# A change to a kernel

A Trainium2 kernel in raw Bass. Each change is traced through the code before it is run; then its result is given, and at the end why.

## The inputs

The reference program's inputs, by name, type and shape:

~~~text
x: float32 [12500, 128]
src: int32 [200000]
dst: int32 [200000]
edge_attr_64: float32 [200000, 64]
L0_gnn_W1: float32 [256, 128]
L0_gnn_b1: float32 [128]
L0_gnn_W2: float32 [128, 1]
L0_gnn_b2: float32 [1]
L0_gnn_Wl: float32 [128, 128]
L0_gnn_bl: float32 [128]
L1_gnn_W1: float32 [320, 128]
L1_gnn_b1: float32 [128]
L1_gnn_ln_g: float32 [128]
L1_gnn_ln_b: float32 [128]
L1_gnn_W2: float32 [128, 128]
L1_gnn_b2: float32 [128]
L1_gnn_gate_w: float32 [64, 1]
L1_gnn_gate_b: float32 [1]
L1_gnn_W_ih: float32 [384, 128]
L1_gnn_b_ih: float32 [384]
L1_gnn_W_hh: float32 [384, 128]
L1_gnn_b_hh: float32 [384]
~~~

## The kernel

This version passes the check below. Parts that the changes do not touch are left out, as marked.

~~~python
from contextlib import ExitStack, contextmanager
import concourse.bass as bass
from concourse import mybir
from concourse.alu_op_type import AluOpType as ALU
ACT = mybir.ActivationFunctionType
F32 = mybir.dt.float32
BF16 = mybir.dt.bfloat16
I32 = mybir.dt.int32
I16 = mybir.dt.int16
P = 128
N = 12500
E = 200000
D = 128
DE = 64
TILES = -(-N // P)
LASTROWS = N - (TILES - 1) * P
CHUNKS = -(-E // P)
BLOCKS = -(-(CHUNKS + TILES - 1) // P)
STEPS = BLOCKS * P
G = 8
R = 4
GROUPS = STEPS // G
BODIES = GROUPS // R
# ... lines 24 to 28 left out
LOW = (1 << 14) - 1
PAD = BASE | (LOW << 14)
assert N <= LOW and EP * EC == E and BODIES * R * G == STEPS and E % P == 64
# ... lines 32 to 39 left out
    def sem(name):
        held.append(nc.alloc_semaphore(name))
        return held[-1]
# ... lines 43 to 48 left out
def constants_stage(nc, s, ins):
    with nc.Block() as block:
# ... lines 51 to 58 left out
        def _(dve):
# ... lines 60 to 64 left out
            dve.tensor_scalar(s.minus_part[:, :], s.part_i[:, 0:1], -1.0, None, ALU.mult)
# ... lines 66 to 77 left out
            dve.tensor_scalar(s.sign[:, 1:8], s.bit[:, 0:7], -2.0, 1.0, ALU.mult, ALU.add)
# ... lines 79 to 81 left out
            dve.tensor_tensor(s.flip[:, 0:8], s.sign[:, 0:8], s.sign[:, 1:9], ALU.mult)
def weights_work(nc, s, ins, ctx, turn):
    sb = lambda name, shape, dt: ctx.enter_context(nc.sbuf_tensor(name, shape, dt))
    sem = s.sem
# ... lines 86 to 97 left out
    w_in, zeroed, chain = sem("weights_in"), sem("w_zeroed"), sem("w_chain")
# ... lines 99 to 103 left out
    def load(sp):
        w1 = ins["L1_gnn_W1"]
        sp.wait_ge(zeroed, 1)
# ... lines 107 to 138 left out
    def clear(dve):
        dve.memset(raw[:, 2:4, :], 0.0).then_inc(zeroed, 1)
        dve.memset(long[:, 3 * D:4 * D], 0.0)
    def centre(dve):
# ... lines 143 to 145 left out
        dve.tensor_scalar(mean[:, :], total[:, :], 1.0 / D, None, ALU.mult).then_inc(chain, 1)
# ... lines 147 to 151 left out
    def copy_turned(dve):
# ... lines 153 to 157 left out
        dve.tensor_tensor(u[:, :], u_ps[:, 0:1], b2[:, :], ALU.add).then_inc(copied, 1)
        dve.tensor_tensor(long[:, 4 * D:6 * D], bi[:, 0:2 * D], bh[:, 0:2 * D], ALU.add)
# ... lines 160 to 200 left out
    _, before, adds, _, left = sort_plan()[-1]
# ... lines 202 to 204 left out
def sort_on_vector(dve, keys, flip, sort_dve, sort_evac, beside={}):
# ... lines 206 to 209 left out
    for n, (e, before, adds, at, left) in enumerate(sort_plan()):
# ... lines 211 to 229 left out
        if e[0] == "flip":
            for q in range(4):
                dve.tensor_scalar(quarter(b, q), quarter(a, q), flip[:, e[1]:e[1] + 1], None,
                                  ALU.mult).then_inc(sort_dve, 1)
# ... lines 234 to 244 left out
    for e, before, adds, at, left in sort_plan():
# ... lines 246 to 257 left out
    for e, before, adds, at, left in sort_plan():
# ... lines 259 to 264 left out
def prepare_stage(nc, s, ins):
    with ExitStack() as ctx:
        sb = lambda name, shape, dt: ctx.enter_context(nc.sbuf_tensor(name, shape, dt))
        sem = s.sem
        keys = [sb("keys_even", [P, ROW], F32), sb("keys_odd", [P, ROW], F32)]
        src_i = sb("src_i", [P, EC], I32)
        dst_i = sb("dst_i", [P, EC], I32)
        dkey = sb("dkey", [P, EC], I32)
        dst_next = sb("dst_next", [P, EC], I32)
        padkey = sb("padkey", [P, P], I32)
# ... lines 275 to 279 left out
        turn = ctx.enter_context(nc.psum_tensor("turn", [P, 16, P], F32))
        xtp = ctx.enter_context(nc.psum_tensor("xtp", [P, 2, 4, P], F32))
        abp = ctx.enter_context(nc.psum_tensor("abp", [P, 2, 2, 2 * D], F32))
        load_weights, store_weights, turn_weights, fold_weights, clear_weights, beside = weights_work(
            nc, s, ins, ctx, turn)
# ... lines 285 to 293 left out
        with nc.Block() as block:
            @block.sync
            def _(sp):
# ... lines 297 to 306 left out
                def load_x(i):
# ... lines 308 to 312 left out
                    if full == 1:
                        sp.wait_ge(x_pad, 1)
                        sp.dma_start(xs[0:LASTROWS, i % 4, 1, :],
                                     ins["x"][(TILES - 1) * P:N, :]).then_inc(x_in[i % 4], 16)
# ... lines 317 to 319 left out
                sp.dma_start(s.bx[0:N, D:2 * D], ins["x"][:, :]).then_inc(x_copied, 16)
# ... lines 321 to 333 left out
                for i in range(NG):
# ... lines 335 to 338 left out
                    out = s.bx[2 * i * P:(2 * i + full) * P, 0:D].rearrange("(t p) d -> p t d", p=P)
                    sp.dma_start(out, ab[:, i % 4, 0:full, :]).then_inc(b_out[i % 4], 16)
                    if full == 1:
                        sp.dma_start(s.bx[(TILES - 1) * P:N, 0:D],
# ... lines 343 to 348 left out
                sp.dma_start(s.keys0.rearrange("(p c) e -> p (c e)", p=P),
                             keys[left].bitcast(I32)[:, :]).then_inc(keys_out, 16)
# ... lines 351 to 402 left out
            def _(dve):
                clear_weights(dve)
                dve.memset(dst_next[:, :], LOW)
                dve.memset(s.falls[:, :], 0.0).then_inc(next_clear, 1)
                dve.memset(padkey[:, :], PAD)
                dve.memset(keys[1].bitcast(I32)[:, EC:ROW], PAD)
                dve.memset(keys[0].bitcast(I32)[:, :], PAD).then_inc(sort_dve, 1)
# ... lines 410 to 421 left out
                dve.tensor_tensor(keys[0].bitcast(I32)[0:EP, 0:EC], src_i[0:EP, :], dst_i[0:EP, :],
# ... lines 423 to 426 left out
                dve.scalar_tensor_tensor(dst_next[0:EP, :], dst_next[0:EP, :], 0, dst_i[0:EP, :],
                                         ALU.add, ALU.is_lt, accum_out=s.falls[0:EP, :])
                sort_on_vector(dve, keys, s.flip, sort_dve, sort_evac, beside)
def regroup_stage(nc, s, ins):
    with ExitStack() as ctx:
        sb = lambda name, shape, dt: ctx.enter_context(nc.sbuf_tensor(name, shape, dt))
        sem = s.sem
        keys = [sb("by_tile_even", [P, ROW], F32), sb("by_tile_odd", [P, ROW], F32)]
        src_i, dst_i, number = (sb(n, [P, EC], I32) for n in ("src_again", "dst_again", "edge_number"))
        tile = sb("edge_tile", [P, EC], I32)
        edge, key, features = sb("edge_idx", [P, 1], I32), sb("edge_key_rows", [P, 1], I32), sb("ef_rows", [P, DE], F32)
        turn = ctx.enter_context(nc.psum_tensor("turn_again", [P, 16, P], F32))
        count = ctx.enter_context(nc.psum_tensor("falls_counted", [P, 512], F32))
# ... lines 440 to 448 left out
        with nc.Block() as block:
            @block.sync
            def _(sp):
                with sp.If(unsorted(sp, mybir.EngineType.SP)):
# ... lines 453 to 458 left out
                    sp.dma_start(s.order.rearrange("(p c) a -> p (c a)", p=P),
                                 keys[1 - left].bitcast(I32)[:, :]).then_inc(order_out, 16)
# ... lines 461 to 499 left out
            def _(dve):
                dve.wait_ge(counted, 1)
                dve.tensor_scalar(s.unsorted[:, :], count[0:1, 0:1], 1.0, None, ALU.min).then_inc(flag_made, 1)
                with dve.If(unsorted(dve, mybir.EngineType.DVE)):
                    dve.memset(keys[1].bitcast(I32)[:, EC:ROW], BASE | ((1 << 25) - 1))
                    dve.memset(keys[0].bitcast(I32)[:, :], BASE | ((1 << 25) - 1)).then_inc(sort_dve, 1)
# ... lines 506 to 511 left out
                    dve.tensor_tensor(keys[0].bitcast(I32)[0:EP, 0:EC], tile[0:EP, :], number[0:EP, :],
                                      ALU.bitwise_or).then_inc(sort_dve, 1)
                    dve.tensor_scalar(dst_i[0:EP, :], dst_i[0:EP, :], 14, BASE, ALU.logical_shift_left,
                                      ALU.bitwise_or).then_inc(keyed, 1)
                    dve.wait_ge(keyed, 2)
                    dve.tensor_tensor(dst_i[0:EP, :], dst_i[0:EP, :], src_i[0:EP, :],
                                      ALU.bitwise_or).then_inc(keyed, 2)
                    sort_on_vector(dve, keys, s.flip, sort_dve, sort_evac)
                    dve.wait_ge(sort_dve, done)
                    dve.tensor_scalar(keys[1 - left].bitcast(I32)[:, :],
                                      keys[left].bitcast(I32)[:, :], (1 << 18) - 1, None,
                                      ALU.bitwise_and).then_inc(sort_dve, 1)
def schedule_stage(nc, s):
    LAYERS = (0, 1)
    with ExitStack() as ctx:
        def sb(name, shape, dt):
            return [ctx.enter_context(nc.sbuf_tensor(f"{name}_{l}", shape, dt)) for l in LAYERS]
        def sem(name):
            return [s.sem(f"{name}_{l}") for l in LAYERS]
        lastkey, ends_i = sb("lastkey", [P, BLOCKS], I32), sb("ends_i", [P, BLOCKS], I32)
        ends, ended = sb("ends", [P, BLOCKS], F32), sb("ended", [P, BLOCKS, TILES], BF16)
        final = sb("final_step", [P, 1], F32)
        past = sb("past", [P, STEPS], BF16)
        chunk_of = sb("chunk_of", [P, BLOCKS], I32)
        rows = sb("rows", [P, BLOCKS, P], I32)
        stepkey, side = sb("stepkey", [P, STEPS], F32), sb("side", [P, STEPS], I32)
        crow = sb("crow", [1, STEPS], F32)
        tile_i, edge_i = sb("tile_i", [1, STEPS], I16), sb("edge_i", [1, STEPS], I16)
        columns = sb("columns_sb", [P, GROUPS, 2, G], I32)
        side_rows = ctx.enter_context(nc.sbuf_tensor("side_rows", [P, BLOCKS, P], I32))
        place_rows = sb("place_rows_sb", [P, BLOCKS, P], BF16)
        counted = ctx.enter_context(nc.psum_tensor("counted", [P, 4, 512], F32))
        few = [ctx.enter_context(nc.psum_tensor(f"few_{l}", [P, 512], F32)) for l in LAYERS]
        turned = ctx.enter_context(nc.psum_tensor("keys_turned", [P, 2, 4, P], F32))
        last_in, chain, ended_made, ended_counted = sem("last_in"), sem("chain"), sem("ended"), sem("ended_counted")
        past_made, listed_up, counted_up = sem("past_made"), sem("listed_up"), sem("counted_up")
# ... lines 548 to 554 stand in the diff
            @block.sync
            def _(sp):
                for l, keys in enumerate((s.keys0, s.keys1)):
                    view = keys[0:STEPS, :].rearrange("(p j) e -> p j e", j=BLOCKS)[:, :, P - 1:P]
                    with nc.allow_non_contiguous_dma(reason="one key of each chunk"):
                        sp.dma_start(lastkey[l][:, :].rearrange("p (j a) -> p j a", a=1), view).then_inc(last_in[l], 16)
                for l in LAYERS:
                    sp.wait_ge(tiles_made[l], 1)
                    sp.dma_start(s.tile_of[l][:, :], tile_i[l][:, :]).then_inc(stored[l], 16)
# ... lines 564 to 570 stand in the diff
                                 place_rows[l][:, :, :]).then_inc(stored[l], 16)
                for l in LAYERS:
                    sp.wait_ge(stored[l], 16 * (3 + l))
            @block.gpsimd
            def _(pool):
                for l, keys in enumerate((s.keys0, s.keys1)):
                    pool.wait_ge(chunk_made[l], 1)
                    for b in range(BLOCKS):
                        pool.indirect_dma_start(
                            out=rows[l][:, b, :], out_offset=None, in_=keys[:, :],
                            in_offset=bass.IndirectOffsetOnAxis(ap=chunk_of[l][:, b:b + 1], axis=0),
                        ).then_inc(rows_in[l], 16)
            @block.tensor
            def _(pe):
                for l in LAYERS:
                    pe.wait_ge(ended_made[l], 1)
                    for j in range(BLOCKS):
                        last = nc.tensor.matmul(few[l][0:TILES, 0:1], ended[l][:, j, :], s.ones_b[:, 0:1],
                                                start=(j == 0), stop=(j == BLOCKS - 1))
                    last.then_inc(ended_counted[l], 1)
                for l in LAYERS:
                    pe.wait_ge(past_made[l], 1)
                    for b in range(BLOCKS):
                        last = nc.tensor.matmul(few[l][:, b:b + 1], past[l][0:TILES, b * P:(b + 1) * P],
                                                s.ones_b[0:TILES, 0:1], start=True, stop=True)
                    last.then_inc(listed_up[l], 1)
                for l in LAYERS:
                    if l:
                        pe.wait_ge(made[0], 1 + len(widths))
                    for b, w in enumerate(widths):
                        last = nc.tensor.matmul(counted[:, b, 0:w], s.ones_b[0:TILES, :],
                                                past[l][0:TILES, b * 512:b * 512 + w], start=True, stop=True)
                    last.then_inc(counted_up[l], 1)
# ... lines 604 to 613 left out
            def _(dve):
                for l in LAYERS:
# ... lines 616 to 619 left out
                    dve.tensor_scalar(ends[l][:, :], ends_i[l][:, :], float(TILES - 1), None,
                                      ALU.min).then_inc(chain[l], 1)
                    dve.wait_ge(chain[l], 2)
                    for j in range(BLOCKS):
                        last = dve.tensor_scalar(ended[l][:, j, :], s.lane_f[:, 0:TILES], ends[l][:, j:j + 1], None,
                                                 ALU.is_ge)
                    last.then_inc(ended_made[l], 1)
                for l in LAYERS:
                    dve.wait_ge(ended_counted[l], 1)
                    dve.tensor_tensor(final[l][0:TILES, :], few[l][0:TILES, 0:1], s.part_f[0:TILES, 0:1],
                                      ALU.add).then_inc(chain[l], 1)
# ... lines 631 to 635 left out
                    dve.tensor_tensor(chunk_of[l][:, :], s.lane_step[:, :], few[l][:, 0:BLOCKS],
                                      ALU.subtract).then_inc(chunk_made[l], 1)
                for l in LAYERS:
                    dve.wait_ge(counted_up[l], 1)
                    for b, w in enumerate(widths):
                        cut = slice(b * 512, b * 512 + w)
                        last = dve.tensor_copy(tile_i[l][:, cut], counted[0:1, b, 0:w])
                        if l == 1:
                            dve.tensor_tensor(crow[l][:, cut], s.step_f[0:1, cut], counted[0:1, b, 0:w],
                                              ALU.subtract).then_inc(chain[l], 1)
                    last.then_inc(tiles_made[l], 1)
                    if l == 1:
                        dve.wait_ge(chain[l], 3 + len(widths))
                        dve.tensor_scalar(edge_i[l][:, :], crow[l][:, :], 2.0, float((E - P) // 64),
                                          ALU.mult, ALU.min).then_inc(tiles_made[l], 1)
                    for n, (b, e) in enumerate(quads):
                        n += l * len(quads)
                        dve.wait_ge(turned_up, n + 1)
                        dve.tensor_copy(stepkey[l][:, b * P:e * P],
                                        turned[:, n % 2].rearrange("p k e -> p (k e)")[:, 0:(e - b) * P]
                                        ).then_inc(evac, 1)
                    dve.wait_ge(evac, (l + 1) * len(quads))
                    dve.tensor_scalar(columns[l][:, :, 0, :],
                                      stepkey[l].bitcast(I32).rearrange("p (g k) -> p g k", k=G), LOW, None,
                                      ALU.bitwise_and).then_inc(made[l], 1)
                    dve.tensor_scalar(side[l][:, :], stepkey[l].bitcast(I32)[:, :], 14, LOW,
                                      ALU.logical_shift_right, ALU.bitwise_and).then_inc(chain[l], 1)
                    dve.wait_ge(chain[l], 4 + l * len(widths))
                    for b, w in enumerate(widths):
                        cut = slice(b * 512, b * 512 + w)
                        groups = slice(b * 512 // G, (b * 512 + w) // G)
                        last = dve.scalar_tensor_tensor(
                            columns[l].bitcast(F32)[:, groups, 1, :],
# ... lines 669 to 674 stand in the diff
                    dve.tensor_scalar(side_rows[:, :, :], rows[l][:, :, :], 14, LOW,
                                      ALU.logical_shift_right, ALU.bitwise_and).then_inc(rows_made[l], 1)
                    dve.wait_ge(rows_made[l], 1)
                    tile = few[l][:, 0:BLOCKS].rearrange("p (b a) -> p b a", a=1).to_broadcast([P, BLOCKS, P])
                    dve.scalar_tensor_tensor(place_rows[l][:, :, :], tile, -float(P), side_rows[:, :, :],
                                             ALU.mult, ALU.add).then_inc(rows_made[l], 1)
def loop_groups(engine, steps, lead):
    for q in range(R):
        steps(q, q, 0)
    with engine.Fori(1, BODIES) as o:
        for q in range(R):
            steps(o * R + q, q, o)
    for q in range(lead):
        steps(GROUPS + q, q, BODIES)
def has(g, back):
    return not isinstance(g, int) or 0 <= g - back < GROUPS
def used(g, n):
    return not isinstance(g, int) or g >= n
def edge_stage0(nc, s, ins):
    W = D + 1
    with ExitStack() as ctx:
        sb = lambda name, shape, dt: ctx.enter_context(nc.sbuf_tensor(name, shape, dt))
        ps = lambda name, shape, dt: ctx.enter_context(nc.psum_tensor(name, shape, dt))
        sem = s.sem
        cols = [sb(f"cols{q}", [P, 2, G], I32) for q in range(R)]
        spread = [sb(f"spread{q}", [P, G * P], BF16) for q in range(R)]
        bx = [sb(f"bxrows{q}", [P, G, 2 * D + 1], F32) for q in range(R)]
        hotT = [sb(f"hotT{i}", [P, G * P], F32) for i in range(2)]
        hotw = [sb(f"hotw{i}", [P, G, P], F32) for i in range(2)]
        h = sb("h", [P, G, D], F32)
        off, off_made = sb("off", [P, G * P], F32), sem("off_made")
        logit = sb("logit", [P, 2, G], F32)
        sig = sb("sig", [P, 2, G], F32)
# ... lines 708 to 713 left out
        w_in, zeroed, steps_in = sem("w2_in"), sem("zeroed"), sem("steps_in")
# ... lines 715 to 722 left out
        acc = s.acc
        with nc.Block() as block:
            @block.sync
            def _(sp):
                def load_cols(g, q):
                    sp.dma_start(cols[q][:, :, :].rearrange("p a k -> p (a k)"),
                                 s.columns[0].rearrange("p g a k -> p (g a k)")[:, bass.ds(g * (2 * G), 2 * G)]
                                 ).then_inc(cols_in[q], 16)
                def load_spread(g, q):
                    row = s.place_rows[0].rearrange("s e -> (s e)").rearrange("(a n) -> a n", a=1)
                    sp.dma_start(spread[q][:, :], row[:, bass.ds(g * (G * P), G * P)].to_broadcast([P, G * P])
                                 ).then_inc(spread_in[q], 16)
                for q in range(R):
                    load_cols(q, q)
                sp.dma_start(tile_of[:, :], s.tile_of[0][:, :]).then_inc(steps_in, 16)
                for q in range(R):
                    load_spread(q, q)
                with nc.allow_non_contiguous_dma(reason="a row for every partition"):
                    sp.dma_start(w2[:, :], ins["L0_gnn_W2"].rearrange("d a -> a d").to_broadcast([P, D])
                                 ).then_inc(w_in, 16)
                    sp.dma_start(b2[:, :], ins["L0_gnn_b2"].rearrange("(a d) -> a d", a=1).to_broadcast([P, 1])
                                 ).then_inc(w_in, 16)
                with sp.Fori(1, BODIES) as o:
                    for q in range(R):
                        sp.wait_ge(hotT_made, (o - 1) * R + q + 1)
                        sp.sem_inc(sp_go, 1)
                        load_spread(o * R + q, q)
                        sp.wait_ge(hotw_made, (o - 1) * (2 * R) + 2 * q + 2)
                        sp.sem_inc(sp_go, 1)
                        sp.wait_ge(rows_in[q], o * (16 * G))
                        sp.sem_inc(sp_go, 1)
                        load_cols(o * R + q, q)
# ... lines 755 to 767 stand in the diff
                with pool.Fori(1, BODIES) as o:
                    for q in range(R):
                        pool.wait_ge(cols_in[q], o * 16 + 16)
                        pool.wait_ge(scattered, (o - 1) * (2 * R) + 2 * q + 2)
                        pool.sem_inc(issue, 1)
# ... lines 773 to 779 stand in the diff
                        par = q % 2
                        tiles = load_values(nc, mybir.EngineType.PE, tile_of[0:1, bass.ds(g * G, G)], TILES - 1)
                        pe.wait_ge(hotT_made, g + 1)
                        for half in range(2):
                            if used(g, 1):
                                pe.wait_ge(pre_used, g * 2 + half - 1)
                            for k in range(4 * half, 4 * half + 4):
                                last = nc.tensor.matmul(pre[:, k, :], hotT[par][:, k * P:(k + 1) * P],
                                                        s.near[:, bass.ds(tiles[k], 1), :], start=True, stop=True)
                            last.then_inc(pre_made, 1)
                    if has(g, 1):
                        v = (q - 1) % R
                        for half in range(2):
                            pe.wait_ge(hotw_made, g * 2 + half - 1)
                            if used(g, 2):
                                pe.wait_ge(added, g * G + 4 * half - 12)
                            for k in range(4 * half, 4 * half + 4):
                                last = nc.tensor.matmul(out[:, k // 2, k % 2, 0:W], hotw[v % 2][:, k, :],
                                                        bx[v][:, k, D:D + W], start=True, stop=True)
                            last.then_inc(scattered, 1)
                loop_groups(pe, steps, 1)
# ... lines 801 to 807 stand in the diff
                        act.wait_ge(spread_in[q], o * 16 + 16)
                        if used(g, 1):
                            act.wait_ge(hotT_made, g)
                        act.sem_inc(act_go, 1)
                        nc.scalar.activation(off[:, :], spread[q][:, :], ACT.Square,
                                             bias=s.minus_part[:, 0:1]).then_inc(off_made, 1)
                        act.wait_ge(off_made, g + 1)
                        if used(g, 2):
                            act.wait_ge(pre_made, g * 2 - 2)
                        act.sem_inc(act_go, 1)
                        nc.scalar.activation(hotT[par][:, :], off[:, :], ACT.Relu, bias=s.one[:, 0:1],
                                             scale=-1.0).then_inc(hotT_made, 1)
                    if has(g, 1):
                        act.wait_ge(dotted, g)
                        if used(g, 3):
                            act.wait_ge(mask_made, g - 2)
                        act.sem_inc(act_go, 1)
                        nc.scalar.activation(sig[:, other, :], logit[:, other, :], ACT.Sigmoid,
                                             bias=b2[:, 0:1]).then_inc(sig_made, 1)
                        act.wait_ge(sig_made, g)
                        if used(g, 3):
                            act.wait_ge(hotw_made, g * 2 - 4)
                        act.sem_inc(act_go, 1)
                        nc.scalar.activation(mask[:, other, :], sig[:, other, :], ACT.Identity,
                                             bias=tiny[:, 0:1]).then_inc(mask_made, 1)
                loop_groups(act, steps, 1)
            @block.vector
            def _(dve):
                dve.memset(tiny[:, :], 1e-30)
# ... lines 837 to 843 stand in the diff
                        v = (q - 1) % R
                        dve.wait_ge(rows_in[v], o * (16 * G) + (0 if q == 0 else 16 * G))
                        if used(g, 2):
                            dve.wait_ge(dotted, g - 1)
                        for half in range(2):
                            dve.wait_ge(pre_made, g * 2 + half - 1)
                            cut = slice(4 * half, 4 * half + 4)
                            dve.tensor_tensor(h[:, cut, :], pre[:, cut, :], bx[v][:, cut, 0:D],
                                              ALU.add).then_inc(pre_used, 1)
                        if used(g, 3):
                            dve.wait_ge(sig_made, g - 2)
                        for half in range(2):
                            dve.wait_ge(pre_used, g * 2 + half - 1)
                            for k in range(4 * half, 4 * half + 4):
                                last = dve.scalar_tensor_tensor(h[:, k, :], h[:, k, :], 0.0, w2[:, :], ALU.max,
                                                                ALU.mult, accum_out=logit[:, other, k:k + 1])
                        last.then_inc(dotted, 1)
                    if has(g, 2):
                        tiles = load_values(nc, mybir.EngineType.DVE, tile_of[0:1, bass.ds((g - 2) * G, G)], TILES - 1)
                    if has(g, 1):
                        dve.wait_ge(mask_made, g)
                    for k in range(G):
                        if has(g, 2):
                            if k % 4 == 0:
                                dve.wait_ge(scattered, g * 2 + k // 4 - 3)
                            if used(g, 3) or k:
                                dve.wait_ge(added, g * G - 2 * G + k)
                            there = acc[:, bass.ds(tiles[k], 1), 0:W]
                            dve.tensor_tensor(there, there, out[:, k // 2, k % 2:k % 2 + 1, 0:W],
                                              ALU.add).then_inc(added, 1)
                        if has(g, 1):
                            last = dve.scalar_tensor_tensor(hotw[other][:, k, :], s.lane[:, :],
                                                            cols[v].bitcast(F32)[:, 1, k:k + 1],
                                                            mask[:, other, k:k + 1].to_broadcast([P, P]),
                                                            ALU.is_equal, ALU.mult)
# ... lines 879 to 896 left out
def node_stage0(nc, s, ins):
    U = 4
    LEAD, FIRST = 8, 12
    with ExitStack() as ctx:
        sb = lambda name, shape, dt: ctx.enter_context(nc.sbuf_tensor(name, shape, dt))
        ps = lambda name, shape: ctx.enter_context(nc.psum_tensor(name, shape, F32))
        sem = s.sem
# ... lines 904 to 926 left out
        with nc.Block() as block:
            @block.sync
            def _(sp):
# ... lines 930 to 933 left out
                def move(i, store, table, tile, done):
                    if isinstance(i, int) and i == PAIRS - 1:
                        a = table[2 * i * P:(2 * i + 1) * P, :].rearrange("(t p) d -> p t d", p=P)
                        b = table[(TILES - 1) * P:N, :]
# ... lines 938 to 1056 left out
            def _(dve):
                sums = acc[:, :, D]
                dve.memset(eps[:, :], 1e-5)
                dve.tensor_scalar(half[:, :], sums, 0.0, 0.5, ALU.is_gt, ALU.mult).then_inc(chain, 1)
                dve.tensor_scalar(den[:, :], sums, 1e-9, None, ALU.add).then_inc(chain, 1)
                dve.wait_ge(chain, 2)
                dve.reciprocal(has[:, :], den[:, :]).then_inc(chain, 1)
                dve.tensor_scalar(kx[:, :], half[:, :], -1.0, 1.0, ALU.mult, ALU.add)
                dve.wait_ge(chain, 3)
                dve.tensor_tensor(ka[:, :], half[:, :], has[:, :], ALU.mult).then_inc(factors, 1)
                dve.wait_ge(factors, 1)
                def steps(i, u, o):
                    if runs(i, 2):
# ... lines 1070 to 1073 left out
                        dve.scalar_tensor_tensor(y[v][:, :, :].rearrange("p t d -> p (t d)"),
                                                 y_ps[:, v % 2, 0:2 * D], 0.0,
                                                 x[v][:, :, :].rearrange("p t d -> p (t d)"),
                                                 ALU.max, ALU.add).then_inc(y_sum, 1)
# ... lines 1078 to 1087 left out
                    if runs(i, 3):
# ... lines 1089 to 1093 left out
                        for t in range(2):
                            last = dve.tensor_scalar(x1[v][:, t, :], y[v][:, t, :], mv[v][:, t, 0:1],
                                                     rstd[v][:, t:t + 1], ALU.subtract, ALU.mult)
# ... lines 1097 to 1104 left out
                    if runs(i, 0):
# ... lines 1106 to 1110 left out
                        for t in range(2):
                            last = dve.scalar_tensor_tensor(mixed[u][:, t, :], x[u][:, t, :],
                                                            kx[:, bass.ds(i * 2 + t, 1)], scaled[u][:, t, :],
                                                            ALU.mult, ALU.add)
                        last.then_inc(mixed_made, 1)
                run_pairs(dve, steps, LEAD, FIRST)
def edge_stage1(nc, s, ins):
    W = D + 1
    with ExitStack() as ctx:
        sb = lambda name, shape, dt: ctx.enter_context(nc.sbuf_tensor(name, shape, dt))
        ps = lambda name, shape, dt: ctx.enter_context(nc.psum_tensor(name, shape, dt))
        sem = s.sem
        step_rows = sb("step_rows1", [2, STEPS], I16)
        tile_of, edge_of = step_rows[0:1, :], step_rows[1:2, :]
        cols = [sb(f"cols1_{q}", [P, 2, G], I32) for q in range(R)]
        spread = [sb(f"spread1_{q}", [P, G * P], BF16) for q in range(2)]
        crows = [sb(f"crows{q}", [P, G, W], F32) for q in range(R)]
# ... lines 1128 to 1130 left out
        w1e2 = sb("w1e2", [P, 2, W], F32)
        hotw = [sb(f"hotw1_{i}", [P, G, P], F32) for i in range(2)]
        h = [sb(f"h1_{i}", [P, G, W], F32) for i in range(2)]
        z = [sb(f"z{i}", [P, G, W], F32) for i in range(2)]
# ... lines 1135 to 1143 left out
        w_in, zeroed, steps_in, negated = sem("w1_in"), sem("zeroed1"), sem("steps1_in"), sem("negated")
# ... lines 1145 to 1156 left out
        slot = [(k // 3, (k % 3) * W) for k in range(G)]
        with nc.Block() as block:
            @block.sync
            def _(sp):
                def load_cols(g, q):
                    sp.dma_start(cols[q][:, :, :].rearrange("p a k -> p (a k)"),
                                 s.columns[1].rearrange("p g a k -> p (g a k)")[:, bass.ds(g * (2 * G), 2 * G)]
# ... lines 1164 to 1178 left out
                sp.wait_ge(zeroed, 1)
                for half in range(2):
                    there = slice(half * DE, (half + 1) * DE)
                    sp.dma_start(w1e2[there, half, 0:D], s.w1e[:, :]).then_inc(w_in, 16)
                    sp.dma_start(w1e2[there, half, D:W], ins["L1_gnn_gate_w"]).then_inc(w_in, 16)
                sp.wait_ge(steps_in, 32)
                def load_features(g, q, features):
                    edges = load_values(nc, mybir.EngineType.SP, edge_of[0:1, bass.ds(g * G, G)], (E - P) // 64)
                    for k in range(G):
                        sp.dma_start(ef[q][:, k, :],
                                     features[bass.ds(edges[k] * 64, P), :]).then_inc(ef_in[q], 16)
                def load_all(features):
                    for q in range(R):
                        load_features(q, q, features)
                    for q in range(2, R):
                        sp.wait_ge(hotT_made, q - 1)
                        load_spread(q, q)
                    with sp.Fori(1, BODIES) as o:
                        for q in range(R):
                            sp.wait_ge(ef_turned, (o - 1) * R + q + 1)
                            sp.sem_inc(sp_go, 1)
                            load_features(o * R + q, q, features)
                            sp.wait_ge(hotT_made, (o - 1) * R + q + 3)
                            sp.sem_inc(sp_go, 1)
                            load_spread(o * R + q, q)
                            sp.wait_ge(hotw_made, (o - 1) * (2 * R) + 2 * q + 2)
                            sp.sem_inc(sp_go, 1)
                            sp.wait_ge(rows_in[q], o * (16 * G))
                            sp.sem_inc(sp_go, 1)
                            load_cols(o * R + q, q)
                regrouped = load_values(nc, mybir.EngineType.SP, s.unsorted[0:1, 0:1], 1)[0]
                with sp.If(regrouped):
                    load_all(s.grouped_features)
                with sp.Else():
                    load_all(ins["edge_attr_64"])
            @block.gpsimd
            def _(pool):
                pool.wait_ge(zeroed, 1)
# ... lines 1217 to 1229 stand in the diff
                with pool.Fori(1, BODIES) as o:
                    for q in range(R):
                        pool.wait_ge(cols_in[q], o * 16 + 16)
                        pool.wait_ge(pre_used, (o - 1) * (2 * R) + 2 * q + 2)
                        pool.sem_inc(issue, 1)
                        gather(q)
            @block.tensor
            def _(pe):
                pe.wait_ge(steps_in, 32)
                pe.wait_ge(w_in, 16 * 7)
                pe.wait_ge(zeroed, R + 3)
                pe.wait_ge(added, 1)
                def steps(g, q, o):
                    if has(g, 0):
                        pe.wait_ge(ef_in[q], o * (16 * G) + 16 * G)
                        if used(g, 1):
                            pe.wait_ge(efT_made, g)
                        for k in range(G // 2):
                            last = nc.tensor.transpose(efT_ps[:, k, :],
                                                       ef[q][:, 2 * k:2 * k + 2, :].rearrange("p a d -> p (a d)"),
                                                       s.ident_f[:, :])
                        last.then_inc(ef_turned, 1)
                    if has(g, 1):
                        par = (q - 1) % 2
                        tiles = load_values(nc, mybir.EngineType.PE, tile_of[0:1, bass.ds((g - 1) * G, G)], TILES - 1)
                        pe.wait_ge(efT_made, g)
                        pe.wait_ge(hotT_made, g)
                        for half in range(2):
                            if used(g, 2):
                                pe.wait_ge(pre_used, g * 2 + half - 3)
                            for k in range(4 * half, 4 * half + 4):
                                nc.tensor.matmul(pre[:, k // 2, k % 2, 0:W], efT[par][:, k // 2, :],
# ... lines 1262 to 1265 left out
                    if has(g, 3):
                        par = (q - 3) % 2
                        for k in range(G):
# ... lines 1269 to 1274 left out
                            last = nc.tensor.matmul(out[:, bank, at:at + W], hotw[par][:, k, :], z[par][:, k, :],
# ... lines 1276 to 1328 left out
            def _(dve):
                dve.memset(w1e2[:, :, :], 0.0).then_inc(zeroed, 1)
                dve.memset(eps[:, :], 1e-5)
                dve.memset(acc[:, :, 0:W], 0.0).then_inc(added, 1)
                dve.wait_ge(w_in, 16 * 7)
                dve.wait_ge(steps_in, 32)
                dve.tensor_scalar(neg_b[:, :], neg_b[:, :], -1.0, None, ALU.mult).then_inc(negated, 1)
                dve.tensor_scalar(gb[:, :], gb[:, :], -1.0, None, ALU.mult).then_inc(negated, 1)
                dve.wait_ge(negated, 2)
                dve.wait_ge(zeroed, R + 3)
                spread_b = neg_b[:, :].rearrange("p (a d) -> p a d", a=1).to_broadcast([P, 4, D])
                def steps(g, q, o):
                    par, other = q % 2, 1 - q % 2
                    if has(g, 1):
# ... lines 1343 to 1348 left out
                        for half in range(2):
                            dve.wait_ge(pre_made, g * 2 + half - 1)
                            cut = slice(4 * half, 4 * half + 4)
                            dve.tensor_tensor(h[other][:, cut, :],
                                              pre.rearrange("p b t d -> p (b t) d")[:, cut, 0:W],
                                              crows[p1][:, cut, :], ALU.add).then_inc(pre_used, 1)
# ... lines 1355 to 1358 left out
                    for k in range(G):
                        if has(g, 2):
                            last = dve.scalar_tensor_tensor(z[par][:, k, 0:D], h[par][:, k, 0:D],
                                                            rstd[:, par, k:k + 1], ln_g[:, :], ALU.mult, ALU.mult)
                            if k % 4 == 3:
                                last.then_inc(scaled, 1)
                        if has(g, 3):
# ... lines 1366 to 1369 left out
                            place = acc[:, bass.ds(tiles[k], 1), 0:W]
                            dve.tensor_tensor(place, place, out[:, bank:bank + 1, at:at + W],
                                              ALU.add).then_inc(added, 1)
# ... lines 1373 to 1377 left out
                    if has(g, 2):
                        v = (q - 2) % R
                        dve.wait_ge(gates_made, g - 1)
                        for k in range(G):
                            last = dve.scalar_tensor_tensor(hotw[par][:, k, :], s.lane[:, :],
                                                            cols[v].bitcast(F32)[:, 1, k:k + 1],
                                                            gate[:, par, k:k + 1].to_broadcast([P, P]),
                                                            ALU.is_equal, ALU.mult)
                            if k % 4 == 3:
                                last.then_inc(hotw_made, 1)
                    if has(g, 1):
# ... lines 1389 to 1391 left out
                        dve.tensor_scalar(eg1[:, other, :], eg[:, other, :], 1.0, None, ALU.add).then_inc(eg1_made, 1)
# ... lines 1393 to 1395 left out
def node_stage1(nc, s, ins, result):
    with ExitStack() as ctx:
        sb = lambda name, shape, dt: ctx.enter_context(nc.sbuf_tensor(name, shape, dt))
        ps = lambda name, shape: ctx.enter_context(nc.psum_tensor(name, shape, F32))
        sem = s.sem
# ... lines 1401 to 1418 left out
        aug_ps = ctx.enter_context(nc.psum_tensor("aug_ps", [P, 2, 1024], BF16))
# ... lines 1420 to 1434 left out
        CHUNK = 14
# ... lines 1436 to 1439 left out
        with nc.Block() as block:
            @block.sync
            def _(sp):
# ... lines 1443 to 1447 left out
                def steps(i, u, o):
# ... lines 1449 to 1451 left out
                    if isinstance(i, int) and i == PAIRS - 1:
# ... lines 1453 to 1455 left out
                        sp.dma_start(x[u][0:LASTROWS, 1, :], s.x1[(TILES - 1) * P:N, :]).then_inc(x_in[u], 16)
# ... lines 1457 to 1466 left out
                sp.dma_start(result[(TILES - 1) * P:N, :], acc[0:LASTROWS, TILES - 1, 0:D]).then_inc(stored, 16)
# ... lines 1468 to 1522 left out
            def _(act):
# ... lines 1524 to 1549 left out
                with act.Fori(0, STORES) as c:
                    for t in range(ON_VECTOR, CHUNK):
                        place = acc[:, bass.ds(c * CHUNK + t, 1), 0:D]
                        last = nc.scalar.activation(place, place, ACT.Identity,
# ... lines 1554 to 1557 left out
            def _(dve):
# ... lines 1559 to 1572 left out
                def steps(i, u, o):
                    par, other = u % 2, 1 - u % 2
                    if runs(i, 4):
# ... lines 1576 to 1579 left out
                        dve.tensor_tensor(kept[par][:, :, :], xi[:, :, :], new[par][:, :, :],
                                          ALU.add).then_inc(kept_made, 1)
                    if runs(i, 3):
                        dve.wait_ge(gates, i - 2)
                        dve.wait_ge(n_made, i - 2)
                        dve.tensor_tensor(t1[other][:, :, :], rz[other][:, :, 0:D], n_ps[:, other, :, D:2 * D],
                                          ALU.mult).then_inc(t1_made, 1)
                    if runs(i, 4):
                        dve.wait_ge(diff_made, i - 3)
                        dve.tensor_tensor(diff[par][:, :, :], rz[par][:, :, D:2 * D], diff[par][:, :, :],
                                          ALU.mult).then_inc(zd_made, 1)
                    if runs(i, 3):
# ... lines 1592 to 1594 left out
                        dve.tensor_tensor(t2[other][:, :, :], t1[other][:, :, :], n_ps[:, other, :, 0:D],
                                          ALU.add).then_inc(t2_made, 1)
                    if runs(i, 4):
                        dve.wait_ge(zd_made, i - 3)
                        dve.tensor_tensor(acc[:, bass.ds((i - 4) * 2, 2), 0:D], kept[par][:, :, :],
                                          diff[par][:, :, :], ALU.add).then_inc(y_made, 1)
# ... lines 1601 to 1617 left out
                dve.tensor_tensor(shift[:, :], mv[:, :, 0], rstd[:, :], ALU.mult).then_inc(rstd_made, 1)
                dve.wait_ge(rstd_made, 2)
                dve.tensor_scalar(shift[:, :], shift[:, :], -1.0, None, ALU.mult).then_inc(rstd_made, 1)
                with dve.Fori(0, STORES) as c:
                    for t in range(ON_VECTOR):
                        place = acc[:, bass.ds(c * CHUNK + t, 1), 0:D]
                        last = dve.tensor_scalar(place, place, mv[:, bass.ds(c * CHUNK + t, 1), 0:1],
                                                 rstd[:, bass.ds(c * CHUNK + t, 1)], ALU.subtract, ALU.mult)
# ... lines 1626 to 1629 left out
def program(nc, ins, out):
    with ExitStack() as ctx:
        s = Shared()
        sb = lambda name, shape, dt: ctx.enter_context(nc.sbuf_tensor(name, shape, dt))
        sem = lambda name: ctx.enter_context(nc.semaphore(name))
# ... lines 1635 to 1639 left out
        s.columns = [nc.dram_tensor(f"columns{l}", (P, GROUPS, 2, G), I32).ap() for l in range(2)]
        s.place_rows = [nc.dram_tensor(f"place_rows{l}", (STEPS, P), BF16).ap() for l in range(2)]
        s.const_i, s.const_f = sem("const_i"), sem("const_f")
        s.keys0 = nc.dram_tensor("keys0", (KEYROWS, P), I32).ap()
        s.keys1 = nc.dram_tensor("keys1", (STEPS, P), I32).ap()
        s.falls, s.unsorted = sb("falls", [P, 1], F32), sb("unsorted", [1, 1], I32)
        s.edge_key = nc.dram_tensor("edge_key", (E, 1), I32).ap()
        s.order = nc.dram_tensor("order", (KEYROWS * P, 1), I32).ap()
        s.grouped_features = nc.dram_tensor("grouped_features", (E, DE), F32).ap()
        s.bx = nc.dram_tensor("bx", (N, 2 * D), F32).ap()
        s.x1 = nc.dram_tensor("x1", (N, D), F32).ap()
        s.c = nc.dram_tensor("c", (N, D), F32).ap()
# ... lines 1652 to 1656 left out
        with ExitStack() as early:
            s.sem = early.enter_context(part_semaphores(nc))
            brief = lambda name, shape, dt: early.enter_context(nc.sbuf_tensor(name, shape, dt))
            s.lane_i, s.part_i = brief("lane_i", [P, P], I32), brief("part_i", [P, P], I32)
            s.lane_f, s.part_f = brief("lane_f", [P, P], F32), brief("part_f", [P, P], F32)
            s.ones_b = brief("ones_b", [P, P], BF16)
            s.lane_step_i, s.lane_step = brief("lane_step_i", [P, BLOCKS], I32), brief("lane_step", [P, BLOCKS], F32)
            s.bit, s.sign, s.flip = brief("bit", [P, 8], I32), brief("sign", [P, 9], F32), brief("flip", [P, 8], F32)
            s.step_i = early.enter_context(nc.sbuf_tensor("step_i", [P, STEPS], I32))
            s.step_f = early.enter_context(nc.sbuf_tensor("step_f", [P, STEPS], F32))
# ... lines 1667 to 1670 left out
        with ExitStack() as late:
            s.acc = late.enter_context(nc.sbuf_tensor("acc", [P, TILES, D + 1], F32))
# ... lines 1673 to 1675 left out
            s.sem = lambda name: late.enter_context(nc.semaphore(name))
            edge_stage1(nc, s, ins)
            node_stage1(nc, s, ins, out)
def kernel(**inputs):
# ... lines 1680 to 1689 left out
    out = nc.dram_tensor("out_0", (N, D), _mybir.dt.float32, kind="ExternalOutput").ap()
# ... lines 1691 to 1693 left out
~~~

## The check

Each version is built for the chip and then run in the instruction-level simulator with its race detector on. The run must end, and the outputs must be finite and agree with the reference within bounds. A version can fail by a data race, a semaphore race, a deadlock, NaN or inf, wrong values, a read of memory that it has not written, or a refusal by the build. The simulator fills memory that was never written with NaN and refuses most reads of bytes that still belong to an earlier tile.

## Change 1, to the kernel above

~~~diff
--- before.py
+++ after.py
@@ -548,7 +548,9 @@
         chunk_made, rows_in, tiles_made, made, stored = (
             sem("chunk_made"), sem("rows_in"), sem("tiles_made"), sem("made"), sem("stored"))
         turned_up, evac = s.sem("turned_up"), s.sem("evac")
-        rows_made = sem("rows_made")
+        rows_made, bounded = sem("rows_made"), sem("bounded")
+        low = ctx.enter_context(nc.sbuf_tensor("in_tile", [P, GROUPS, G], F32))
+        beyond = ctx.enter_context(nc.sbuf_tensor("beyond", [P, GROUPS, G], I32))
         widths = [min(512, STEPS - 512 * b) for b in range(-(-STEPS // 512))]
         quads = [(b, min(b + 4, BLOCKS)) for b in range(0, BLOCKS, 4)]
         with nc.Block() as block:
@@ -564,7 +566,7 @@
                 sp.wait_ge(tiles_made[1], 2)
                 sp.dma_start(s.edge_of[:, :], edge_i[1][:, :]).then_inc(stored[1], 16)
                 for l in LAYERS:
-                    sp.wait_ge(made[l], 1 + len(widths))
+                    sp.wait_ge(made[l], 2 + len(widths))
                     sp.dma_start(s.columns[l][:, :, :, :], columns[l][:, :, :, :]).then_inc(stored[l], 16)
                     sp.wait_ge(rows_made[l], 2)
                     sp.dma_start(s.place_rows[l].rearrange("(b p) e -> p b e", p=P),
@@ -669,6 +671,17 @@
                             counted[:, b, 0:w].rearrange("p (g k) -> p g k", k=G), -float(P),
                             side[l][:, cut].rearrange("p (g k) -> p g k", k=G), ALU.mult, ALU.add)
                         last.then_inc(made[l], 1)
+                    dve.wait_ge(made[l], 1 + len(widths))
+                    place, index = columns[l].bitcast(F32)[:, :, 1, :], columns[l][:, :, 0, :]
+                    dve.tensor_scalar(low[:, :, :], place, 0.0, None, ALU.is_ge).then_inc(bounded[l], 1)
+                    dve.wait_ge(bounded[l], 1)
+                    dve.scalar_tensor_tensor(low[:, :, :], place, float(P - 1), low[:, :, :], ALU.is_le,
+                                             ALU.mult).then_inc(bounded[l], 1)
+                    dve.wait_ge(bounded[l], 2)
+                    dve.tensor_scalar(beyond[:, :, :], low[:, :, :], -float(LOW + 1), float(LOW + 1), ALU.mult,
+                                      ALU.add).then_inc(bounded[l], 1)
+                    dve.wait_ge(bounded[l], 3)
+                    dve.tensor_tensor(index, index, beyond[:, :, :], ALU.add).then_inc(made[l], 1)
                     dve.wait_ge(rows_in[l], 16 * BLOCKS)
                     if l == 1:
                         dve.wait_ge(rows_made[0], 2)
@@ -755,13 +768,16 @@
             @block.gpsimd
             def _(pool):
                 for q in range(R):
+                    nc.gpsimd.memset(bx[q][:, :, 0:2 * D], 0.0).then_inc(zeroed, 1)
                     nc.gpsimd.memset(bx[q][:, :, 2 * D:2 * D + 1], 1.0).then_inc(zeroed, 1)
                 def gather(q):
                     for k in range(G):
                         pool.indirect_dma_start(
                             out=bx[q][:, k, 0:2 * D], out_offset=None, in_=s.bx[:, :],
                             in_offset=bass.IndirectOffsetOnAxis(ap=cols[q][:, 0, k:k + 1], axis=0),
+                            bounds_check=N - 1, oob_is_err=False,
                         ).then_inc(rows_in[q], 16)
+                pool.wait_ge(zeroed, 2 * R + 1)
                 for q in range(R):
                     pool.wait_ge(cols_in[q], 16)
                     gather(q)
@@ -773,7 +789,7 @@
                         gather(q)
             @block.tensor
             def _(pe):
-                pe.wait_ge(zeroed, R + 1)
+                pe.wait_ge(zeroed, 2 * R + 1)
                 pe.wait_ge(steps_in, 16)
                 def steps(g, q, o):
                     if has(g, 0):
@@ -801,7 +817,7 @@
             @block.scalar
             def _(act):
                 act.wait_ge(w_in, 32)
-                act.wait_ge(zeroed, R + 1)
+                act.wait_ge(zeroed, 2 * R + 1)
                 def steps(g, q, o):
                     par, other = q % 2, 1 - q % 2
                     if has(g, 0):
@@ -837,7 +853,7 @@
                 dve.memset(acc[:, :, 0:W], 0.0).then_inc(zeroed, 1)
                 dve.wait_ge(w_in, 32)
                 dve.wait_ge(steps_in, 16)
-                dve.wait_ge(zeroed, R + 1)
+                dve.wait_ge(zeroed, 2 * R + 1)
                 def steps(g, q, o):
                     par, other = q % 2, 1 - q % 2
                     if has(g, 1):
@@ -1217,13 +1233,15 @@
                 for i in range(2):
                     nc.gpsimd.memset(z[i][:, :, D:W], 1.0).then_inc(zeroed, 1)
                 for q in range(R):
-                    nc.gpsimd.memset(crows[q][:, :, D:W], 0.0).then_inc(zeroed, 1)
+                    nc.gpsimd.memset(crows[q][:, :, :], 0.0).then_inc(zeroed, 1)
                 def gather(q):
                     for k in range(G):
                         pool.indirect_dma_start(
                             out=crows[q][:, k, 0:D], out_offset=None, in_=s.c[:, :],
                             in_offset=bass.IndirectOffsetOnAxis(ap=cols[q][:, 0, k:k + 1], axis=0),
+                            bounds_check=N - 1, oob_is_err=False,
                         ).then_inc(rows_in[q], 16)
+                pool.wait_ge(zeroed, R + 3)
                 for q in range(R):
                     pool.wait_ge(cols_in[q], 16)
                     gather(q)
~~~

### Trace

1. The diff, hunk by hunk.
 - Schedule names: semaphore pair `bounded`; SBUF `low` [P,208,8] F32 and `beyond` [P,208,8] I32, one of each for both layers.
 - Schedule SP: the store of `columns[l]` waits for `made[l]` at `2 + len(widths)` rather than `1 + len(widths)`.
 - Schedule DVE: four new operations per layer that add 0 or 16384 to the index half of `columns[l]`; the last one increments `made[l]`.
 - Edge stage 0 Pool: `bx[q][:, :, 0:2 * D]` is zeroed, the gather gets `bounds_check=N - 1, oob_is_err=False`, and Pool waits for `zeroed` at `2 * R + 1`.
 - Edge stage 0 PE, ACT and DVE: `zeroed` waits go from `R + 1` to `2 * R + 1`.
 - Edge stage 1 Pool: the `crows` memset covers all W columns, the gather gets the bounds check, and Pool waits for `zeroed` at `R + 3`.

2. Numbers. TILES = 98, CHUNKS = 1563, BLOCKS = ceil(1660/128) = 13, STEPS = 1664, GROUPS = 208, BODIES = 52, LOW = 16383. `widths` is [512, 512, 512, 128], so its length is 4.

3. Count of `made[l]`. The masking `tensor_scalar` into `columns[l][:, :, 0, :]` gives 1. The four passes of the `widths` loop, each with `last.then_inc(made[l], 1)`, give 5. The new add gives 6. SP waits for 6, so the store follows the add. PE still has `pe.wait_ge(made[0], 1 + len(widths))`, which is 5. Can 5 be met too early? The sixth increment is issued after DVE's own wait for 5, so value 5 still means that the four reads of `counted` are finished. The new operations do not read PSUM, so PE may overwrite `counted` then.

4. Dependencies among the new DVE operations. `dve.wait_ge(made[l], 1 + len(widths))` orders both halves of `columns` before they are read. `bounded[l]` runs 1, 2, 3 with a wait after each; thus `low` is written, updated in place, then read into `beyond`, and the final add waits for 3. The Trainium skill's Vector page says that back-to-back operations do not make a same-engine read-after-write safe; every such link here has its wait.

5. `low` and `beyond` are shared by the layers. Can layer 1 overwrite bytes that layer 0 still reads? For `low`, the last layer 0 reader increments `bounded[0]` to 3, which DVE waits for. For `beyond`, the last reader is the layer 0 add, and no DVE wait asks for `made[0]` at 6. However, DVE next issues `side_rows` with `rows_made[0]` and executes `dve.wait_ge(rows_made[l], 1)` inside layer 0. VectorE is strict FIFO, and that later operation's completion stands behind the add, just as the existing `last.then_inc(...)` groups count on. So the add is over before layer 1 begins.

6. Values. `low` = (place >= 0), then (place <= 127) * `low`, so 1 exactly when the edge belongs to the step's tile. `beyond` = low * -16384 + 16384 is 0 or 16384. The sum of the I32 add is at most 16383 + 16384 = 32767, far below 2^24, so exact. An in-tile edge keeps an index of at most 12499. An out-of-tile edge gets at least 16384, above the bound 12499. A PAD key has 16383 in its upper field, from `LOW << 14`: even for tile 97 its place is 3967, so it is skipped.

7. Operand legality. All operands are SBUF, start at partition 0, have 4-byte dtypes, and use [P,208,8] patterns with later steps inside the row. `columns[l].bitcast(F32)[:, ..., 1, :]` is an existing form, and F32 input to I32 output appears already in `chunk_of`. Nothing touches PSUM.

8. What do skipped rows feed in stage 0? `bx[q]` keeps zeros, or a gather from four groups earlier: finite either way. The whole 2D width and the ones column are memset, so no byte is unwritten. `h` becomes finite, `sig` lies in 0 to 1, and `hotw` is (lane == place) * mask; with place outside 0..127 its row is all zero. The scatter matmul adds 0 times finite data. In-tile rows are gathered as before, so sums are unchanged.

9. Stage 0 `zeroed`. Pool's two memsets for each of four q give 8 and DVE's `acc` memset gives 1: total 9 = `2 * R + 1`. PE, ACT, DVE and Pool all ask for 9. Could Pool hang? DVE issues its `tiny` and `acc` memsets ahead of its waits on `w_in`, `steps_in` and `zeroed`, so 9 is reached. Pool's wait precedes its first gather, closing the write-after-write between memset and DMA.

10. Gather counts. Each `indirect_dma_start` still carries `.then_inc(rows_in[q], 16)`, 128 per group. For o = 0, 1 and 51 the DVE waits `o * (16 * G) + ...` are unchanged. The DMA page says that all SWDGE engines post their +1; it does not say how skipped elements are treated. Nothing printed makes the completion depend on the index values. Buffer reuse is still guarded: at o = 1, q = 0, Pool waits for `scattered` 2; at o = 51, q = 3, for 408.

11. Stage 1. `zeroed`: two `z` memsets, four `crows` memsets and DVE's `w1e2` memset make 7 = `R + 3`, as before. Column D of `crows` is still zero. Pool's early `pool.wait_ge(zeroed, 1)` keeps SP's wait for 1 tied to DVE's memset. DVE performs `w1e2` first, so Pool's wait for 7 has no cycle, and it orders the memset of `crows` before the gathers. Stale or zero `crows` rows give finite `h`; the `eps` memset of 1e-5 is printed although its use is not. Their `hotw` rows are zero by the same equality test.

12. Space. `low` and `beyond` add 13312 bytes per partition. The printed schedule buffers come to about 118.7 KB, giving about 132 KB, with about 15.8 KB in `early`. If `s.near` is [P,98,128] F32 and already alive, 50176 more bring it near 198000 of about 212,800. The remaining shared buffers are left out, so the sum cannot be completed; no printed line shows an overflow. Two more semaphores per part is small growth.

13. Weighing. The riskiest new access is the read of skipped rows of `bx` and `crows`; full memsets and `pool.wait_ge(zeroed, ...)` before the first gather close it, and the `is_equal` factor removes its weight. The next is reuse of `beyond`, closed by the `rows_made[0]` wait. The open remainder is the unseen SBUF total. The forecast is that the version passes.

Verdict before the run: it passes the check (chance of passing: 85 in 100).

### Result

The version passed the check. It also gave the right result on a Trainium2 chip.

## Why change 1 passed

A near version failed with a semaphore race:

~~~text
SemaphoreRace: Pool (I-4870) waits for semaphore $104 zeroed >= 8, which can be met by Pool (I-4861) (incremented it to 1), Pool (I-4862) (incremented it to 2), Pool (I-4863) (incremented it to 3), DVE (I-6055) (incremented it to 4), Pool (I-4864) (incremented it to 5), Pool (I-4865) (incremented it to 6), Pool (I-4866) (incremented it to 7), Pool (I-4867) (incremented it to 8) and also by Pool (I-4861) (incremented it to 1), Pool (I-4862) (incremented it to 2), Pool (I-4863) (incremented it to 3), Pool (I-4864) (incremented it to 5), Pool (I-4865) (incremented it to 6), Pool (I-4866) (incremented it to 7), Pool (I-4867) (incremented it to 8), Pool (I-4868) (incremented it to 9): on hardware [cut]
~~~

From that version to this one:

~~~diff
--- before.py
+++ after.py
@@ -778,5 +778,5 @@
                             bounds_check=N - 1, oob_is_err=False,
                         ).then_inc(rows_in[q], 16)
-                pool.wait_ge(zeroed, 2 * R)
+                pool.wait_ge(zeroed, 2 * R + 1)
                 for q in range(R):
                     pool.wait_ge(cols_in[q], 16)
~~~

The added `pool.wait_ge(zeroed, 2 * R + 1)` is the likeliest place to break. Stage 0 has nine increments of `zeroed`: two Pool memsets for each of four `q`, plus DVE's `acc` memset. At 9 only one set of increments can meet the wait, namely all of them, so every memset is finished before the first gather.

The near version waits for 8. The message names two ways to reach it: I-4861 to I-4867 with DVE's I-6055, or I-4861 to I-4868 without DVE. DVE is not ordered against Pool, so 8 does not say which increment is missing. The rule comes from the message: different increments must not be able to meet one wait.

By program order I-4867 is likely the zeroing of `bx[3]` and I-4868 its ones column. If so, the first combination leaves only column `2 * D` pending, which the gather does not write, and PE, ACT and DVE still ask for 9. Whether the near version's data would have come out wrong is not shown.

Skipped rows stay finite because the whole buffer is memset before the gathers, and `ALU.is_equal` gives them zero weight.

The trace in hindsight. Step 9 decided it: it counted 8 + 1 = 9 and placed the wait before the first gather.

Step 8 is false in "a gather from four groups earlier": a slot skipped repeatedly keeps an older row, some multiple of four groups back; it is finite all the same. Step 12 is false in "Two more semaphores per part": only the schedule stage gains semaphores, `bounded_0` and `bounded_1`.

Other numbers recount correctly: 6 for `made`, 7 in stage 1, 408 in step 10, and in step 12 13312 bytes.

Step 10 left open how skipped elements affect completion, and step 12 the total with left-out buffers. The simulator pass settles both for the build and check; the separate correct chip run supports the completion count there.

To carry over. When a change adds increments to a semaphore that two unordered engines raise, recount the total and check that each wait on it, a new one included, asks for a value that only one set of increments can reach.
